# A change to a kernel

A Trainium2 kernel in Tile for eight cores. Each change is traced through the code before it is run; then its result is given, and at the end why.

## The reference

~~~python
import numpy as np
import jax
import jax.numpy as jnp
def _softmax(x, axis=-1):
    return jax.nn.softmax(x, axis=axis)
def _gelu(x):
    return jax.nn.gelu(x, approximate=True)
def _silu(x):
    return jax.nn.silu(x)
def _sigmoid(x):
    return jax.nn.sigmoid(x)
def _layernorm(x, axis=-1, eps=1e-5):
    m = jnp.mean(x, axis=axis, keepdims=True)
    v = jnp.var(x, axis=axis, keepdims=True)
    return (x - m) / jnp.sqrt(v + eps)
def _scatter_add(tgt, idx, src, axis=0):
    return tgt.at[idx].add(src)
def _segment_sum(src, seg, n):
    return jax.ops.segment_sum(src, seg, n)
kernel_name = 'mk_conv_seq_d1_conv_nchw512_a78a9c'
def setup_float32(seed: int = 0):
    np.random.seed(seed)
    _w = jnp.asarray
    def _rec_inputs():
        import jax
        import jax.numpy as jnp
        _gk = jax.random.key(0)
        x = -0.000125 + 0.9999 * jax.random.normal(jax.random.fold_in(_gk, 1), (4, 512, 128, 128), jnp.float32)
        return x
    x = _rec_inputs()
    def _L0_conv_setup():
        import jax, jax.numpy as jnp
        import numpy as np
        B, C, H, W = (4, 512, 128, 128)
        CQ = C // 8
        key = jax.random.key(0)
        ks = jax.random.split(key, 8)
        s = 0.05
        return {'x': jax.random.normal(ks[0], (B, C, H, W), jnp.float32), 'Wq': jax.random.normal(ks[1], (CQ, C), jnp.float32) * s, 'bq': jax.random.normal(ks[2], (CQ,), jnp.float32) * s, 'Wk': jax.random.normal(ks[3], (CQ, C), jnp.float32) * s, 'bk': jax.random.normal(ks[4], (CQ,), jnp.float32) * s, 'Wv': jax.random.normal(ks[5], (C, C), jnp.float32) * s, 'bv': jax.random.normal(ks[6], (C,), jnp.float32) * s, 'gamma': jax.random.uniform(ks[7], (1,), jnp.float32)}
    _L0_conv_all = _L0_conv_setup()
    _L0_conv_in = {k: v for k, v in _L0_conv_all.items() if k in ('Wq', 'bq', 'Wk', 'bk', 'Wv', 'bv', 'gamma', )}
    del _L0_conv_all
    return {
        "x": x,
        "L0_conv_Wq": _L0_conv_in["Wq"],
        "L0_conv_bq": _L0_conv_in["bq"],
        "L0_conv_Wk": _L0_conv_in["Wk"],
        "L0_conv_bk": _L0_conv_in["bk"],
        "L0_conv_Wv": _L0_conv_in["Wv"],
        "L0_conv_bv": _L0_conv_in["bv"],
        "L0_conv_gamma": _L0_conv_in["gamma"],
    }
def reference_float32(x, L0_conv_Wq, L0_conv_bq, L0_conv_Wk, L0_conv_bk, L0_conv_Wv, L0_conv_bv, L0_conv_gamma):
    import jax
    import jax.numpy as jnp
    def _L0_conv_ref(x, Wq, bq, Wk, bk, Wv, bv, gamma):
        import jax, jax.numpy as jnp
        import numpy as np
        B, C, H, W = (4, 512, 128, 128)
        CQ = C // 8
        q = jnp.einsum('oc,bchw->bohw', Wq, x) + bq[None, :, None, None]
        k = jnp.einsum('oc,bchw->bohw', Wk, x) + bk[None, :, None, None]
        v = jnp.einsum('oc,bchw->bohw', Wv, x) + bv[None, :, None, None]
        h = x.shape[2]
        energy_H = jnp.einsum('bchw,bciw->bhwi', q, k)
        diag = jnp.eye(h, dtype=bool)[:, None, :]
        energy_H = jnp.where(diag, -jnp.inf, energy_H)
        energy_W = jnp.einsum('bchw,bchj->bhwj', q, k)
        attn = jax.nn.softmax(jnp.concatenate([energy_H, energy_W], axis=-1), axis=-1)
        attn_H, attn_W = (attn[..., :h], attn[..., h:])
        out = jnp.einsum('bciw,bhwi->bchw', v, attn_H)
        out = out + jnp.einsum('bchj,bhwj->bchw', v, attn_W)
        return gamma[0] * out + x
    def _gn(v, G=32, eps=1e-5):
        B_, C_, H_, W_ = v.shape
        g = v.reshape(B_, G, C_ // G, H_, W_)
        m = jnp.mean(g, axis=(2, 3, 4), keepdims=True)
        s = jnp.var(g, axis=(2, 3, 4), keepdims=True)
        return ((g - m) / jnp.sqrt(s + eps)).reshape(v.shape)
    def _ln_c(v, eps=1e-6):
        m = jnp.mean(v, axis=1, keepdims=True)
        s = jnp.var(v, axis=1, keepdims=True)
        return (v - m) / jnp.sqrt(s + eps)
    def _ln_t(v, eps=1e-5):
        m = jnp.mean(v, axis=-1, keepdims=True)
        s = jnp.var(v, axis=-1, keepdims=True)
        return (v - m) / jnp.sqrt(s + eps)
    def _to_tokens(v):
        B_, C_, H_, W_ = v.shape
        return v.reshape(B_, C_, H_ * W_).transpose(0, 2, 1)
    def _from_tokens(t, like):
        B_, C_, H_, W_ = like.shape
        return t.transpose(0, 2, 1).reshape(B_, C_, H_, W_)
    x = _L0_conv_ref(x, L0_conv_Wq, L0_conv_bq, L0_conv_Wk, L0_conv_bk, L0_conv_Wv, L0_conv_bv, L0_conv_gamma)
    return x
_drawn_inputs = setup_float32
def setup_float32(seed=0):
    import zlib
    import numpy as np
    out = dict(_drawn_inputs(seed))
    spreads = {}
    factors = {}
    for name, (base, spread) in spreads.items():
        noise = np.random.default_rng([zlib.crc32(name.encode()), seed]).standard_normal(out[name].shape)
        drawn = base * np.exp(spread * noise) if base else spread * noise
        out[name] = jnp.asarray(drawn.astype(out[name].dtype))
    for name, factor in factors.items():
        out[name] = (out[name] * factor).astype(out[name].dtype)
    return out
def setup_inputs():
    return {k: jnp.asarray(v).astype(jnp.bfloat16) for k, v in setup_float32(0).items()}
def reference(**inputs):
    out = reference_float32(**{k: v.astype(jnp.float32) for k, v in inputs.items()})
    return jax.tree.map(lambda v: v.astype(jnp.bfloat16), out)
~~~

## The kernel

This version passes the check below.

~~~python
from concourse import bass, mybir
from concourse.libnrt import logical_to_physical_core_id, get_dma_mask_from_physical, PhysicalAddress
from concourse.masks import make_identity
BF = mybir.dt.bfloat16
F32 = mybir.dt.float32
ACTF = mybir.ActivationFunctionType
ALU = mybir.AluOpType
AX = mybir.AxisListType
GROUPS = [list(range(8))]
P = 128
def input_shard_spec():
    return {"x": (None, None, ("core_a", "core_b", "hbm"), None)}
def kernel(tc, ins, outs):
    nc = tc.nc
    x, out = ins["x"], outs[0]
    pid = nc.sync.partition_id()
    def gather(land, z, stream):
        with tc.collective(replica_groups=GROUPS, shared_outs=[land], sems=1,
                           stream=stream, alternate_barrier_sems=True) as cc:
            for arm in tc.SwitchCoreId([mybir.EngineType.Pool], n=256):
                r = arm.logical % 8
                me = arm.pa.phys
                def phys(s):
                    return logical_to_physical_core_id(arm.logical - r + s, arm.node_id_4) % 128
                if r == 0:
                    cc.wait_entry_barrier(synchronizes=[])
                    n = sum(get_dma_mask_from_physical(phys(s), me).bit_count() for s in range(1, 8))
                    cc.wait_inc(cc.sems[0], n, acquire=[land])
                else:
                    pa = PhysicalAddress.from_phys(phys(0))
                    cc.remote_dma(land[:, r - 1], z, remote_sem=cc.sems[0], pid=pa.pnc, routing_id=pa.rid,
                                  dma_engine_mask=get_dma_mask_from_physical(me, phys(0)))
    def alltoall(*moves):
        k = len(moves)
        dsts, srcs = [m[0] for m in moves], [m[1] for m in moves]
        swap = [len(d.shape) == 3 and d.shape[1] == 16 for d in dsts]
        pushed = nc.gpsimd.remote_dma_broadcast_local_sem_inc
        made = {}
        with tc.collective(replica_groups=GROUPS, shared_outs=dsts, shared_ins=srcs, sems=2 * k + 2, stream="x",
                           alternate_barrier_sems=True) as cc:
            landed, fetched, done, sent = cc.sems[:k], cc.sems[k:2 * k], cc.sems[2 * k], cc.sems[2 * k + 1]
            def transfers(m, to, mask, pnc, rid):
                key = (m, to, mask, pnc, rid)
                if key in made:
                    return made[key]
                d, s, _ = moves[m]
                engines = [e for e in range(16) if mask >> e & 1]
                def piece(a, b):
                    dst = bass.Dst(b) if rid is None else bass.Dst(b, rid=rid, pnc=pnc, write_sem=landed[m].sem)
                    return [bass.Src(a, pnc=pnc, read_sem=done.sem)], [dst]
                if swap[m]:
                    calls = []
                    for half in range(2):
                        lists = [[] for _ in engines]
                        for i in range(16):
                            p = 16 * to + i
                            lists[i % len(engines)] += [piece(s[p:p + 1, j], d[j:j + 1, i]) for j in range(8 * half, 8 * half + 8)]
                        calls.append([bass.RemoteDMATransfer(dma_engine_mask=1 << e, pieces=l) for e, l in zip(engines, lists)])
                else:
                    calls = [[bass.RemoteDMATransfer(dma_engine_mask=mask, pieces=[
                        piece(s[:, t, 256 * to:256 * to + 256], d[:, t, 0:256]) for t in range(2)])]]
                made[key] = calls
                return calls
            def n_fetch(mask):
                return [mask.bit_count() * (2 if w else 1) for w in swap]
            for arm in tc.SwitchCoreId([mybir.EngineType.Pool], n=256):
                r = arm.logical % 8
                me = arm.pa.phys
                def phys(s):
                    return logical_to_physical_core_id(arm.logical - r + s, arm.node_id_4) % 128
                if r == 0:
                    cc.wait_entry_barrier(synchronizes=[])
                    own = n_fetch(get_dma_mask_from_physical(phys(1), me))
                    reads = sum(own) + sum(sum(n_fetch(get_dma_mask_from_physical(phys(s), me))) for s in range(1, 8))
                    for m, d in enumerate(dsts):
                        cc.wait_inc(landed[m], 14 + own[m], acquire=[d])
                    cc.wait_inc(done, reads, acquire=[], acquire_for_writing=srcs)
                else:
                    pa = PhysicalAddress.from_phys(phys(0))
                    mask = get_dma_mask_from_physical(me, phys(0))
                    for m, (d, s, pat) in enumerate(moves):
                        cc.remote_dma_broadcast_einops(d, s, remote_sem=landed[m], rearrange=pat, local_sem=sent)
                    for m in range(k):
                        for call in transfers(m, r, mask, pa.pnc, None):
                            cc.remote_dma_fused(call, local_sem=fetched[m])
                        if r == 1:
                            for call in transfers(m, 0, mask, pa.pnc, pa.rid):
                                cc.remote_dma_fused(call, local_sem=sent)
                    n = n_fetch(mask)
                    for m, d in enumerate(dsts):
                        cc.wait_inc(landed[m], 14, acquire=[d])
                        cc.wait_inc(fetched[m], n[m], acquire=[d])
                    cc.wait_inc(sent, k * pushed + (sum(n) if r == 1 else 0), acquire=[], acquire_for_writing=srcs)
    with (
        tc.sbuf_pool(name="const", bufs=1) as cp,
        tc.sbuf_pool(name="xp", bufs=3) as xp,
        tc.sbuf_pool(name="vp", bufs=3) as vp,
        tc.sbuf_pool(name="dbl", bufs=2) as dp,
        tc.sbuf_pool(name="single", bufs=1) as sp,
        tc.sbuf_pool(name="small", bufs=2) as mp,
        tc.sbuf_pool(name="work", bufs=2) as wp,
        tc.sbuf_pool(name="land", bufs=2) as lp,
        tc.psum_pool(name="big", bufs=4) as pb,
        tc.psum_pool(name="pe", bufs=2) as pe,
        tc.psum_pool(name="pt", bufs=2) as pt,
    ):
        xt, vt, vot, oht, pr, pctt = {}, {}, {}, {}, {}, {}
        qkt = sp.tile([P, 2, 8, 16, 16], BF, name="qkt")
        qks, qkc = qkt[0:64], qkt[64:128]
        ident = cp.tile([P, P], BF, name="ident")
        negid = cp.tile([P, P], BF, name="negid")
        wqkT = cp.tile([P, 4, P], BF, name="wqkT")
        wvT = cp.tile([P, 4, 512], BF, name="wvT")
        bqk = cp.tile([P, 1], F32, name="bqk")
        gam = cp.tile([P, 1], F32, name="gam")
        gbv = cp.tile([P, 4], F32, name="gbv")
        bqkb = cp.tile([P, 1], BF, name="bqkb")
        gamb = cp.tile([P, 1], BF, name="gamb")
        bvb = cp.tile([P, 4], BF, name="bvb")
        def load_x(b):
            t = xp.tile([P, 2, 4, 1024], BF, name="xs")
            for G in range(2):
                for k in range(0, 4, 2):
                    nc.sync.dma_start(out=t[:, G, k:k + 2], in_=x[b, k * P:(k + 2) * P, 8 * G:8 * G + 8].rearrange("(k p) h w -> p k (h w)", p=P))
            xt[b] = t
        sa = vp.tile([P, 16, 256], BF, name="vrow")
        sb = vp.tile([P, 16, 256], BF, name="vrow")
        wqk = sb[:, 0:2].rearrange("p a c -> p (a c)")
        wv = sa[:].rearrange("p (m a) c -> p m (a c)", m=4)[:, :, 0:512]
        nc.scalar.dma_start(out=wqk[0:64], in_=ins["L0_conv_Wq"][:, :])
        nc.scalar.dma_start(out=wqk[64:128], in_=ins["L0_conv_Wk"][:, :])
        load_x(0)
        nc.scalar.dma_start(out=wv, in_=ins["L0_conv_Wv"].rearrange("(m p) c -> p m c", p=P))
        with nc.allow_non_contiguous_dma(reason="small"):
            nc.scalar.dma_start(out=bqkb[0:64], in_=ins["L0_conv_bq"].rearrange("(p o) -> p o", o=1))
            nc.scalar.dma_start(out=bqkb[64:128], in_=ins["L0_conv_bk"].rearrange("(p o) -> p o", o=1))
            nc.scalar.dma_start(out=bvb[:], in_=ins["L0_conv_bv"].rearrange("(m p) -> p m", p=P))
            nc.scalar.dma_start(out=gamb[:], in_=ins["L0_conv_gamma"].rearrange("(p o) -> p o", o=1).broadcast_to([P, 1]))
        make_identity(nc, ident[:])
        nc.vector.tensor_scalar_mul(negid[:], ident[:], -1e30)
        nc.vector.tensor_copy(bqk[:], bqkb[:])
        nc.vector.tensor_copy(gam[:], gamb[:])
        nc.vector.tensor_scalar(gbv[:], bvb[:], gam[:], None, op0=ALU.mult)
        tq = pt.tile([P, 4, P], BF, name="tps")
        for k in range(4):
            nc.tensor.transpose(tq[:, k], wqk[:, k * P:(k + 1) * P], ident[:])
        nc.vector.tensor_copy(wqkT[:], tq[:])
        for k in range(4):
            tv = pt.tile([P, 4, P], BF, name="tps")
            for m in range(4):
                nc.tensor.transpose(tv[:, m], wv[:, m, k * P:(k + 1) * P], ident[:])
            nc.vector.tensor_copy(wvT[:, k].rearrange("p (m c) -> p m c", m=4), tv[:])
        def qk_proj(b):
            xs = xt[b]
            qrow = sp.tile([64, 2048], BF, name="qrow")
            for g in range(4):
                ps = pb.tile([P, 512], F32, name="big")
                for k in range(4):
                    nc.tensor.matmul(ps[:], wqkT[:, k], xs[:, g // 2, k, (g % 2) * 512:(g % 2) * 512 + 512], start=(k == 0), stop=(k == 3))
                nc.scalar.activation(qrow[:, g * 512:(g + 1) * 512], ps[0:64], ACTF.Identity, bias=bqk[0:64])
                for t in range(2):
                    nc.vector.tensor_scalar(
                        qks[:, t, :, :, g * 4:(g + 1) * 4].rearrange("p s w h -> p h s w"),
                        ps[64 * t:64 * t + 64].rearrange("p (h s w) -> p h s w", h=4, s=8),
                        bqk[64 * t:64 * t + 64], None, op0=ALU.add)
            pr[b] = [qrow]
        def v_proj(u):
            b, f = u // 2, u % 2
            xs = xt[b]
            vt[u] = vp.tile([P, 16, 256], BF, name="vrow")
            for h2 in range(8):
                ps = pb.tile([P, 2, 256], F32, name="big")
                for i in range(2):
                    h = 2 * h2 + i
                    for k in range(4):
                        nc.tensor.matmul(ps[:, i], xs[:, h // 8, k, (h % 8) * P:(h % 8 + 1) * P], wvT[:, k, 256 * f:256 * f + 256],
                                         start=(k == 0), stop=(k == 3))
                nc.scalar.activation(vt[u][:, 2 * h2:2 * h2 + 2], ps[:], ACTF.Copy, scale=gam[:])
        def mv_qk():
            return (qkc.rearrange("p t r w h -> p t (r w h)"), qks.rearrange("p t r w h -> p t (r w h)"),
                    "R p t (S e) -> S p t (R e)")
        def mv_v(u):
            vot[u] = dp.tile([P, 16, 256], BF, name="vo")
            return (vot[u][:], vt[u][:], "R (S w) h c -> S (R h) w c")
        def mv_o(u):
            oht[u] = dp.tile([P, 16, 256], BF, name="ohr")
            return (oht[u][:], vot[u][:], "R (S h) w c -> S (R w) h c")
        def mv_st(b):
            sr = mp.tile([P, 16, 4], BF, name="sr")
            pr[b].append(sr)
            return (sr[:], pr[b][2][:], "R (S h) w c -> S (R w) h c")
        def col_weights(b):
            pct = sp.tile([P, 16, P], BF, name="pct")
            sc = mp.tile([P, 16, 4], BF, name="sc")
            lh = mp.tile([P, 16], F32, name="lh")
            nc.vector.memset(sc[:, :, 3:4], 0.0)
            for g in range(4):
                qcg = wp.tile([P, 4, 8, 16], BF, name="qcg")[64:128]
                nc.vector.tensor_copy(qcg, qkc[:, 0, :, 4 * g:4 * g + 4, :].rearrange("p r w h -> p w r h"))
                e = pe.tile([P, 4, P], F32, name="e")
                nc.tensor.matmul(e[:], negid[:], ident[:].unsqueeze(1).broadcast_to([P, 4, P]), start=True, stop=False)
                for i in range(4):
                    w = 4 * g + i
                    nc.tensor.matmul(e[:, i], qcg[:, i].rearrange("p r h -> p (r h)"), qkc[:, 1, :, w, :], start=False, stop=(i == 3))
                nc.vector.tensor_reduce(sc[:, 4 * g:4 * g + 4, 0], e[:], axis=AX.X, op=ALU.max, negate=True)
                pc = wp.tile([P, 4, P], BF, name="pc")
                for i in range(4):
                    w = 4 * g + i
                    nc.scalar.activation(pc[:, i], e[:, i], ACTF.Exp, bias=sc[:, w, 0:1], accum_out=lh[:, w:w + 1])
                tp = pt.tile([P, 4, P], BF, name="tps")
                for i in range(4):
                    nc.tensor.transpose(tp[:, i], pc[:, i], ident[:])
                nc.scalar.copy(pct[:, 4 * g:4 * g + 4], tp[:])
            nc.vector.tensor_copy(sc[:, :, 1], lh[:])
            nc.vector.tensor_tensor(sc[:, :, 2], lh[:], sc[:, :, 1], op=ALU.subtract)
            pr[b] += [pct, sc]
        def row_weights(b):
            qrow = pr[b][0]
            prow = sp.tile([P, 16, P], BF, name="prow")
            nmw = mp.tile([P, 16], F32, name="nmw")
            lw = mp.tile([P, 16], F32, name="lw")
            for g in range(4):
                e = pe.tile([P, 4, P], F32, name="e")
                for i in range(4):
                    h = 4 * g + i
                    kr = qks[:, 1, :, :, h].rearrange("p s w -> p (s w)")
                    nc.tensor.matmul(e[:, i], qrow[:, h * P:(h + 1) * P], kr, start=True, stop=True)
                nc.vector.tensor_reduce(nmw[:, 4 * g:4 * g + 4], e[:], axis=AX.X, op=ALU.max, negate=True)
                for i in range(4):
                    h = 4 * g + i
                    nc.scalar.activation(prow[:, h], e[:, i], ACTF.Exp, bias=nmw[:, h:h + 1], accum_out=lw[:, h:h + 1])
            pr[b] += [prow, nmw, lw]
        def column(u):
            pct, vo = pctt.get(u // 2) or pr[u // 2][1], vot[u]
            for w2 in range(8):
                ps = pb.tile([P, 2, 256], F32, name="big")
                for i in range(2):
                    w = 2 * w2 + i
                    nc.tensor.matmul(ps[:, i], pct[:, w], vo[:, w], start=True, stop=True)
                if w2 % 4 != 3:
                    nc.scalar.copy(vo[:, 2 * w2:2 * w2 + 2], ps[:])
                else:
                    nc.vector.tensor_copy(vo[:, 2 * w2:2 * w2 + 2], ps[:])
        def combine(b):
            _, _, _, sr, prow, nmw, lw = pr[b]
            lhr = mp.tile([P, 16], F32, name="lhr")
            nm = mp.tile([P, 16], F32, name="nm")
            ab = mp.tile([P, 2, 16], F32, name="ab")
            den = mp.tile([P, 2, 16], F32, name="den")
            rl = mp.tile([P, 16], F32, name="rl")
            nmr = sr[:, :, 0]
            nc.vector.tensor_tensor(lhr[:], sr[:, :, 1], sr[:, :, 2], op=ALU.add)
            nc.vector.tensor_tensor(nm[:], nmr, nmw[:], op=ALU.min)
            nc.vector.tensor_tensor(ab[:, 0], nm[:], nmr, op=ALU.subtract)
            nc.vector.tensor_tensor(ab[:, 1], nm[:], nmw[:], op=ALU.subtract)
            nc.scalar.activation(ab[:], ab[:], ACTF.Exp)
            nc.vector.tensor_tensor(den[:, 0], ab[:, 0], lhr[:], op=ALU.mult)
            nc.vector.tensor_tensor(den[:, 1], ab[:, 1], lw[:], op=ALU.mult)
            nc.vector.tensor_tensor(rl[:], den[:, 0], den[:, 1], op=ALU.add)
            nc.vector.reciprocal(rl[:], rl[:])
            nc.vector.tensor_tensor(ab[:], ab[:], rl[:].unsqueeze(1).broadcast_to([P, 2, 16]), op=ALU.mult)
            dg = sp.tile([P, 16, P], BF, name="dg")
            pwt = sp.tile([P, 16, P], BF, name="pwt")
            for g in range(4):
                tp = pt.tile([P, 4, P], BF, name="tps")
                for i in range(4):
                    h = 4 * g + i
                    nc.vector.tensor_scalar(prow[:, h], prow[:, h], ab[:, 1, h:h + 1], None, op0=ALU.mult)
                    nc.vector.tensor_scalar(dg[:, h], ident[:], ab[:, 0, h:h + 1], None, op0=ALU.mult)
                    nc.tensor.transpose(tp[:, i], prow[:, h], ident[:])
                nc.scalar.copy(pwt[:, 4 * g:4 * g + 4], tp[:])
            pctt[b] = pr[b][1]
            pr[b] = (dg, pwt)
        def final(u, G):
            b, f = u // 2, u % 2
            ohr, xs, vrow = oht[u], xt[b], vt[u]
            dg, pwt = pr[b]
            for g in (2 * G, 2 * G + 1):
                for m in range(2):
                    ps = pb.tile([P, 512], F32, name="big")
                    for i in range(4):
                        h = 4 * g + i
                        nc.tensor.matmul(ps[:, i * P:(i + 1) * P], vrow[:, h, m * P:(m + 1) * P], pwt[:, h], start=True, stop=False)
                        nc.tensor.matmul(ps[:, i * P:(i + 1) * P], ohr[:, h, m * P:(m + 1) * P], dg[:, h], start=False, stop=True)
                    k = 2 * f + m
                    xv = xs[:, G, k, (g % 2) * 512:(g % 2) * 512 + 512]
                    nc.vector.scalar_tensor_tensor(xv, ps[:], gbv[:, k:k + 1], xv, op0=ALU.add, op1=ALU.add)
        def emit(u, G):
            b, f = u // 2, u % 2
            zs = xt[b][:, G, 2 * f:2 * f + 2]
            land = lp.tile([P, 7, 2, 1024], BF, name="land")
            gather(land[:], zs, f"z{G}")
            ov = out[b, 256 * f:256 * f + 256].rearrange("(k p) h w -> p k (h w)", p=P)
            for r in range(8):
                o = r * 2048 + G * 1024
                nc.sync.dma_start(out=ov[:, :, o:o + 1024], in_=zs if r == 0 else land[:, r - 1], cond=(pid == 0), cond_hint=True)
        qk_proj(0)
        alltoall(mv_qk())
        load_x(1)
        v_proj(0)
        alltoall(mv_v(0))
        load_x(2)
        v_proj(1)
        col_weights(0)
        alltoall(mv_v(1), mv_st(0))
        row_weights(0)
        column(0)
        alltoall(mv_o(0))
        for u in range(8):
            b, f = u // 2, u % 2
            if u + 2 < 8:
                if f == 0:
                    qk_proj(b + 1)
                    v_proj(u + 2)
                    alltoall(mv_qk(), mv_v(u + 2))
                else:
                    v_proj(u + 2)
                    col_weights(b + 1)
                    alltoall(mv_v(u + 2), mv_st(b + 1))
                    row_weights(b + 1)
            if f == 0:
                combine(b)
            final(u, 0)
            emit(u, 0)
            final(u, 1)
            if u + 1 < 8:
                column(u + 1)
                alltoall(mv_o(u + 1))
            emit(u, 1)
            if u == 1:
                load_x(3)
~~~

## The check

Each version is built for the chip and then run in the instruction-level simulator with its race detector on. The run must end, and the outputs must be finite and agree with the reference within bounds. A version can fail by a data race, a semaphore race, a deadlock, NaN or inf, wrong values, a read of memory that it has not written, or a refusal by the build. The simulator fills memory that was never written with NaN and refuses most reads of bytes that still belong to an earlier tile. Tile gives a tile its slot at its first write; tiles of one tag take their slots in the order in which the code first writes them, while other ready work may be reordered; a deadlock over slots is found when the kernel is built. The race detector takes semaphore waits and drains, with what follows from them, as order. Queue order serves between TensorE's matmuls and transposes, except in the row-tile case below; on another engine it does not order a compute instruction's write after an earlier compute instruction's read, whatever the distance. It also counts as data races, when nothing orders them, two engines on one PSUM bank and 32-partition quadrant, reads included; two matmuls from different row tiles of one tiling mode into one bank and quadrant; and two Pool instructions in which different Q7 cores both read or both write the same 16 partitions, the cores being counted from each operand's start partition. A wait on an engine's compute instruction covers its earlier compute instructions. Most reads of SBUF or PSUM bytes last written under another tensor's name are refused, padding included.

## Change 1, to the kernel above

~~~diff
--- before.py
+++ after.py
@@ -30,14 +30,16 @@
                     pa = PhysicalAddress.from_phys(phys(0))
                     cc.remote_dma(land[:, r - 1], z, remote_sem=cc.sems[0], pid=pa.pnc, routing_id=pa.rid,
                                   dma_engine_mask=get_dma_mask_from_physical(me, phys(0)))
+    made_any = []
     def alltoall(*moves):
         k = len(moves)
         dsts, srcs = [m[0] for m in moves], [m[1] for m in moves]
         swap = [len(d.shape) == 3 and d.shape[1] == 16 for d in dsts]
         pushed = nc.gpsimd.remote_dma_broadcast_local_sem_inc
         made = {}
-        with tc.collective(replica_groups=GROUPS, shared_outs=dsts, shared_ins=srcs, sems=2 * k + 2, stream="x",
+        with tc.collective(replica_groups=GROUPS, shared_outs=dsts, shared_ins=srcs, sems=2 * k + 2 if made_any else 60, stream="x",
                            alternate_barrier_sems=True) as cc:
+            made_any.append(1)
             landed, fetched, done, sent = cc.sems[:k], cc.sems[k:2 * k], cc.sems[2 * k], cc.sems[2 * k + 1]
             def transfers(m, to, mask, pnc, rid):
                 key = (m, to, mask, pnc, rid)
@@ -123,10 +125,10 @@
                 for k in range(0, 4, 2):
                     nc.sync.dma_start(out=t[:, G, k:k + 2], in_=x[b, k * P:(k + 2) * P, 8 * G:8 * G + 8].rearrange("(k p) h w -> p k (h w)", p=P))
             xt[b] = t
-        sa = vp.tile([P, 16, 256], BF, name="vrow")
-        sb = vp.tile([P, 16, 256], BF, name="vrow")
-        wqk = sb[:, 0:2].rearrange("p a c -> p (a c)")
-        wv = sa[:].rearrange("p (m a) c -> p m (a c)", m=4)[:, :, 0:512]
+        sa = vp.tile([P, 2, 16 * P], BF, name="vrow")
+        sb = vp.tile([P, 2, 16 * P], BF, name="vrow")
+        wqk = sb[:, 0, 0:512]
+        wv = sa[:, 0].rearrange("p (m c) -> p m c", m=4)
         nc.scalar.dma_start(out=wqk[0:64], in_=ins["L0_conv_Wq"][:, :])
         nc.scalar.dma_start(out=wqk[64:128], in_=ins["L0_conv_Wk"][:, :])
         load_x(0)
@@ -150,6 +152,16 @@
             for m in range(4):
                 nc.tensor.transpose(tv[:, m], wv[:, m, k * P:(k + 1) * P], ident[:])
             nc.vector.tensor_copy(wvT[:, k].rearrange("p (m c) -> p m c", m=4), tv[:])
+        units = [(0, 0, 128), (0, 128, 128), (0, 256, 256)] + [(b, 256 * f, 256) for b in range(1, 4) for f in range(2)]
+        halves = {}
+        def unit_tile(pool, name, u):
+            if u == 1:
+                t = halves[name]
+            else:
+                t = halves[name] = pool.tile([P, 2, 16 * P], BF, name=name)
+            if u < 2:
+                return t[:, u].rearrange("p (h c) -> p h c", h=16)
+            return t[:].rearrange("p a f -> p (a f)").rearrange("p (h c) -> p h c", h=16)
         def qk_proj(b):
             xs = xt[b]
             qrow = sp.tile([64, 2048], BF, name="qrow")
@@ -164,27 +176,28 @@
                         ps[64 * t:64 * t + 64].rearrange("p (h s w) -> p h s w", h=4, s=8),
                         bqk[64 * t:64 * t + 64], None, op0=ALU.add)
             pr[b] = [qrow]
-        def v_proj(u):
-            b, f = u // 2, u % 2
-            xs = xt[b]
-            vt[u] = vp.tile([P, 16, 256], BF, name="vrow")
-            for h2 in range(8):
-                ps = pb.tile([P, 2, 256], F32, name="big")
-                for i in range(2):
-                    h = 2 * h2 + i
+        def v_proj(u, G):
+            b, c0, W = units[u]
+            xs, n = xt[b], 512 // W
+            if G == 0:
+                vt[u] = unit_tile(vp, "vrow", u)
+            for hg in range(8 * G // n, 8 * (G + 1) // n):
+                ps = pb.tile([P, n, W], F32, name="big")
+                for i in range(n):
+                    h = n * hg + i
                     for k in range(4):
-                        nc.tensor.matmul(ps[:, i], xs[:, h // 8, k, (h % 8) * P:(h % 8 + 1) * P], wvT[:, k, 256 * f:256 * f + 256],
+                        nc.tensor.matmul(ps[:, i], xs[:, h // 8, k, (h % 8) * P:(h % 8 + 1) * P], wvT[:, k, c0:c0 + W],
                                          start=(k == 0), stop=(k == 3))
-                nc.scalar.activation(vt[u][:, 2 * h2:2 * h2 + 2], ps[:], ACTF.Copy, scale=gam[:])
+                nc.scalar.activation(vt[u][:, n * hg:n * hg + n], ps[:], ACTF.Copy, scale=gam[:])
         def mv_qk():
             return (qkc.rearrange("p t r w h -> p t (r w h)"), qks.rearrange("p t r w h -> p t (r w h)"),
                     "R p t (S e) -> S p t (R e)")
         def mv_v(u):
-            vot[u] = dp.tile([P, 16, 256], BF, name="vo")
-            return (vot[u][:], vt[u][:], "R (S w) h c -> S (R h) w c")
+            vot[u] = unit_tile(dp, "vo", u)
+            return (vot[u], vt[u], "R (S w) h c -> S (R h) w c")
         def mv_o(u):
-            oht[u] = dp.tile([P, 16, 256], BF, name="ohr")
-            return (oht[u][:], vot[u][:], "R (S h) w c -> S (R w) h c")
+            oht[u] = unit_tile(dp, "ohr", u)
+            return (oht[u], vot[u], "R (S h) w c -> S (R w) h c")
         def mv_st(b):
             sr = mp.tile([P, 16, 4], BF, name="sr")
             pr[b].append(sr)
@@ -231,16 +244,17 @@
                     nc.scalar.activation(prow[:, h], e[:, i], ACTF.Exp, bias=nmw[:, h:h + 1], accum_out=lw[:, h:h + 1])
             pr[b] += [prow, nmw, lw]
         def column(u):
-            pct, vo = pctt.get(u // 2) or pr[u // 2][1], vot[u]
-            for w2 in range(8):
-                ps = pb.tile([P, 2, 256], F32, name="big")
-                for i in range(2):
-                    w = 2 * w2 + i
+            b, c0, W = units[u]
+            pct, vo, n = pctt.get(b) or pr[b][1], vot[u], 512 // W
+            for wg in range(16 // n):
+                ps = pb.tile([P, n, W], F32, name="big")
+                for i in range(n):
+                    w = n * wg + i
                     nc.tensor.matmul(ps[:, i], pct[:, w], vo[:, w], start=True, stop=True)
-                if w2 % 4 != 3:
-                    nc.scalar.copy(vo[:, 2 * w2:2 * w2 + 2], ps[:])
+                if wg % 4 != 3:
+                    nc.scalar.copy(vo[:, n * wg:n * wg + n], ps[:])
                 else:
-                    nc.vector.tensor_copy(vo[:, 2 * w2:2 * w2 + 2], ps[:])
+                    nc.vector.tensor_copy(vo[:, n * wg:n * wg + n], ps[:])
         def combine(b):
             _, _, _, sr, prow, nmw, lw = pr[b]
             lhr = mp.tile([P, 16], F32, name="lhr")
@@ -272,60 +286,83 @@
             pctt[b] = pr[b][1]
             pr[b] = (dg, pwt)
         def final(u, G):
-            b, f = u // 2, u % 2
+            b, c0, W = units[u]
             ohr, xs, vrow = oht[u], xt[b], vt[u]
             dg, pwt = pr[b]
             for g in (2 * G, 2 * G + 1):
-                for m in range(2):
+                for m in range(W // P):
                     ps = pb.tile([P, 512], F32, name="big")
                     for i in range(4):
                         h = 4 * g + i
                         nc.tensor.matmul(ps[:, i * P:(i + 1) * P], vrow[:, h, m * P:(m + 1) * P], pwt[:, h], start=True, stop=False)
                         nc.tensor.matmul(ps[:, i * P:(i + 1) * P], ohr[:, h, m * P:(m + 1) * P], dg[:, h], start=False, stop=True)
-                    k = 2 * f + m
+                    k = c0 // P + m
                     xv = xs[:, G, k, (g % 2) * 512:(g % 2) * 512 + 512]
                     nc.vector.scalar_tensor_tensor(xv, ps[:], gbv[:, k:k + 1], xv, op0=ALU.add, op1=ALU.add)
+            emit(u, G)
         def emit(u, G):
-            b, f = u // 2, u % 2
-            zs = xt[b][:, G, 2 * f:2 * f + 2]
-            land = lp.tile([P, 7, 2, 1024], BF, name="land")
-            gather(land[:], zs, f"z{G}")
-            ov = out[b, 256 * f:256 * f + 256].rearrange("(k p) h w -> p k (h w)", p=P)
+            b, c0, W = units[u]
+            nk = W // P
+            zs = xt[b][:, G, c0 // P:c0 // P + nk]
+            if G == 0:
+                land = lp.tile([P, 7, 2048], BF, name="land")[:, :, 0:nk * 1024].rearrange("p r (k f) -> p r k f", k=nk)
+            else:
+                land = nc.dram_tensor(f"land{u}", [7, P, nk, 1024], BF).ap().rearrange("r p k f -> p r k f")
+            gather(land, zs, f"z{G}")
+            ov = out[b, c0:c0 + W].rearrange("(k p) h w -> p k (h w)", p=P)
             for r in range(8):
                 o = r * 2048 + G * 1024
                 nc.sync.dma_start(out=ov[:, :, o:o + 1024], in_=zs if r == 0 else land[:, r - 1], cond=(pid == 0), cond_hint=True)
+        def V(u):
+            v_proj(u, 0)
+            v_proj(u, 1)
+        def F(u):
+            final(u, 0)
+            final(u, 1)
         qk_proj(0)
         alltoall(mv_qk())
         load_x(1)
-        v_proj(0)
+        V(0)
         alltoall(mv_v(0))
         load_x(2)
-        v_proj(1)
+        V(1)
         col_weights(0)
         alltoall(mv_v(1), mv_st(0))
         row_weights(0)
         column(0)
         alltoall(mv_o(0))
-        for u in range(8):
-            b, f = u // 2, u % 2
-            if u + 2 < 8:
-                if f == 0:
-                    qk_proj(b + 1)
-                    v_proj(u + 2)
-                    alltoall(mv_qk(), mv_v(u + 2))
-                else:
-                    v_proj(u + 2)
-                    col_weights(b + 1)
-                    alltoall(mv_v(u + 2), mv_st(b + 1))
-                    row_weights(b + 1)
-            if f == 0:
-                combine(b)
-            final(u, 0)
-            emit(u, 0)
-            final(u, 1)
-            if u + 1 < 8:
-                column(u + 1)
-                alltoall(mv_o(u + 1))
-            emit(u, 1)
-            if u == 1:
-                load_x(3)
+        v_proj(2, 0)
+        combine(0)
+        F(0)
+        column(1)
+        alltoall(mv_o(1))
+        v_proj(2, 1)
+        alltoall(mv_v(2))
+        F(1)
+        qk_proj(1)
+        alltoall(mv_qk())
+        column(2)
+        alltoall(mv_o(2))
+        V(3)
+        alltoall(mv_v(3))
+        F(2)
+        load_x(3)
+        for b in range(1, 4):
+            u = 2 * b + 1
+            col_weights(b)
+            V(u + 1)
+            alltoall(mv_v(u + 1), mv_st(b))
+            row_weights(b)
+            column(u)
+            alltoall(mv_o(u))
+            combine(b)
+            if b < 3:
+                qk_proj(b + 1)
+                alltoall(mv_qk())
+            F(u)
+            column(u + 1)
+            alltoall(mv_o(u + 1))
+            if b < 3:
+                V(u + 2)
+                alltoall(mv_v(u + 2))
+            F(u + 1)
~~~

### Trace

1. The diff, hunk by hunk.
- `made_any`: the first `alltoall` asks for 60 semaphores on stream "x"; later ones ask for `2 * k + 2`.
- `sa`, `sb`: same 8192 bytes per partition, shape [P, 2, 2048], tag "vrow"; `wqk` and `wv` use half 0.
- `units`, `halves`, `unit_tile`: nine units. Units 0 and 1 are 128 channels each and share one tile per tag; the rest are 256 channels.
- `v_proj(u, G)`: half of the rows per call; the "big" bank is cut into `n` by `W`.
- `mv_v`, `mv_o`, `column`, `final`: same work through `units[u]`; `final` now calls `emit`.
- `emit`: G=0 lands in the SBUF tag "land"; G=1 lands in a DRAM tensor `land{u}`.
- Driver: a new call order, with V and F helpers.

2. Semaphores. The first call is `alltoall(mv_qk())` with k=1, which uses indices `cc.sems[0]` to `cc.sems[3]` of 60. Later calls with k=2 ask for six. The Trainium skill gives 256 semaphores per core, of which some are reserved, and 60 alone does not exceed that. How a stream hands them out lies in unprinted builder code. The wait counts are unchanged: `14 + own[m]` and `14`. `swap` is still true for [P, 16, 128], since `d.shape[1] == 16`, so `n_fetch` still counts two calls.

3. Staging. `wv = sa[:, 0].rearrange("p (m c) -> p m c", m=4)` gives [P, 4, 512], which the Wv load fills entirely. `wqk` is [P, 512], filled by the 0:64 and 64:128 loads. Every byte that the transposes read is written under the tile's own name. Closed.

4. Shared halves. Can `halves[name]` be overwritten before unit 1 takes it? For "vrow" the order is V(0), V(1), v_proj(2, 0). For "vo" it is mv_v(0), mv_v(1), mv_v(2). For "ohr" it is mv_o(0), mv_o(1), mv_o(2). Each name is asked for by u=1 before u=2. Half u covers 2048 elements, viewed as 16 x 128. Writes to half 1 do not touch half 0. Closed.

5. PSUM. For W=128, n=4: a tile is [P, 4, 128] F32, which is 2048 bytes, one bank. `v_proj(0, 0)` runs hg 0 and 1 and `v_proj(0, 1)` runs 2 and 3. For W=256, n=2: hg 0..3, then 4..7. Each group ends its four k matmuls before the next `start`, which clears bits and not data. `column` with n=4 runs wg 0..3 and covers w 0..15. Closed.

6. Slots. "vrow", three: sa, sb, U01; U2 takes sa's, U3 sb's, U4 U01's. F(1) comes before V(4). U5 takes U2's after F(2), U6 takes U3's after F(3), U7 U4's after F(4), U8 U5's after F(5). "vo", two: U3 takes U01's after alltoall(mv_o(1)), and U4 takes U2's after alltoall(mv_o(2)). "ohr": U3 reuses U01's after F(1), U4 reuses U2's after F(2). "xs": `load_x(3)` takes xt[0]'s slot and is written after F(2). No request precedes the last reader of the slot it needs.

7. Single buffers. `pct` for b=1 is written in col_weights(1), after column(2). `prow` is rewritten by row_weights(1) after combine(0). `dg` and `pwt` are rewritten by combine(1) after F(2). `qks` and `qrow` are rewritten by qk_proj(1) after row_weights(0); `qkc` for b=1 arrives after col_weights(0). In the loop, qk_proj(b+1) follows row_weights(b) and col_weights(b). `pr[b]` holds seven items when combine unpacks it. column(1) finds `pctt[0]` since combine(0) has run.

8. Landing in DRAM. `land` is viewed as [P, 7, nk, 1024], so `land[:, r - 1]` is [P, nk, 1024], matching `zs` for nk 1 or 2. Names land0 to land8 are distinct, so no tensor is reused. Core 0 reads slots 0..6 after `acquire=[land]`; other cores skip the reads by `cond=(pid == 0)`. A DMA may write HBM. Whether the collective's helper accepts a plain DRAM tensor as `shared_outs` is not printed, so this stays a small build risk.

9. Coverage. F(0), F(1), F(2) give b=0 channels 0:128, 128:256, 256:512; the loop gives F(3) to F(8), both halves of b=1..3. The offsets `r * 2048 + G * 1024` are as before. No output is missed.

10. x in place. `final` writes `xv = xs[:, G, k, ...]` through `scalar_tensor_tensor(xv, ps[:], gbv..., xv)`, replacing x by the output. `v_proj` reads `xs[:, h // 8, k, ...]` for all k in 0..3. Does every v_proj of a batch precede the first `final` of that batch?
- b=1: V(3) precedes F(3); in the loop V(4) precedes F(3) as well. Good.
- b=2: V(5) is issued at the end of iteration b=1 and V(6) in b=2 before F(5). Good.
- b=3: V(7) and V(8) precede F(7). Good.
- b=0: V(0) and V(1) precede F(0). Unit 2 is `(0, 256, 256)`, also b=0. The order is `v_proj(2, 0)`, `combine(0)`, `F(0)`, `column(1)`, `alltoall(mv_o(1))`, `v_proj(2, 1)`.

11. That last call by hand. F(0) runs final(0, 0) and final(0, 1). With c0=0 and W=128, m is only 0 and k=0. final(0, 1) takes g=2 and 3 and writes `xs[:, 1, 0, 0:512]` and `xs[:, 1, 0, 512:1024]`: all of G=1, channel block 0. Then `v_proj(2, 1)` runs hg 4..7, h 8..15, and reads `xs[:, 1, k, ...]` for k=0..3. At k=0 it reads the finished output for channels 0..127 instead of x. `v_proj(2, 0)` reads only G=0 and came before, so it is right. Tile keeps program order for this read after write, so every schedule reads the changed block; there is no race here, only a wrong value.

12. Does another copy of x serve? `xs = xt[b]` with b=0 is the same tile, and load_x(0) runs once. No second copy exists.

13. Size. The error in v is Wv (std 0.05) over 128 channels times the added term gamma·attention + gamma·bv. Wq·x has std about 1.1 over 64 terms, so energies have std near 10 and the softmax is peaked; the attention output is of order 1. The error in v is about 0.05·√128 ≈ 0.57 times gamma times that, and gamma scales it again on output. It enters rows 8..15 of each core's 16 rows for channels 256..511 of batch 0, and through the column sums all rows of that part. Gamma is a uniform draw whose value is not printed; unless it is small, the errors are tenths against an output of order 1. Values remain finite.

14. Weighing. The semaphore request and the DRAM landing rest on unseen builder code and show no printed fault. Slots and orders close in steps 6 and 7. The certain fault is step 11: `v_proj(2, 1)` after `F(0)` reads x already overwritten, on every schedule. The forecast is a run that ends with finite, wrong values in batch 0, channels 256 to 511.

Verdict before the run: it gives wrong values (chance of passing: 6 in 100).

### Result

The version gave wrong values.

~~~text
AssertionError: relative error 2.440927e-02 > 2e-2
assert 0.024409274838027933 < 0.02
~~~

## Trying a fix

Step 11 found this fault: `v_proj(2, 1)` reads channel block 0 after `final(0, 1)` rewrote it. The message's 2.440927e-02 against 2e-2 is the resulting wrong-value error. The read must come before `final(0, 1)`; placing it after `final(0, 0)` keeps the interleaving.

~~~diff
--- before.py
+++ after.py
@@ -334,8 +334,9 @@
         v_proj(2, 0)
         combine(0)
-        F(0)
+        final(0, 0)
+        v_proj(2, 1)
+        final(0, 1)
         column(1)
         alltoall(mv_o(1))
-        v_proj(2, 1)
         alltoall(mv_v(2))
         F(1)
~~~

`final(0, 0)` writes only G=0, and `v_proj(2, 1)` reads only G=1, which is still x there. The tile `vt[2]` already has its slot, and no new buffer or semaphore is asked for. Every other `v_proj` and `qk_proj` precedes the first `final` of its batch. The remaining risk is a second fault behind the comparison, since the error stood only slightly above the bound; the printed code shows none, so a pass is likely. Chance of passing: 92 in 100.

The patched version passed the check.

The run confirms the order `final(0, 0)`, `v_proj(2, 1)`, `final(0, 1)`: with it the outputs agree with the reference, though the patched version was not run on a chip. The patch cures the fault by reading G=1 before its overwrite, and adds no wait to the code. It gives up the place of `v_proj(2, 1)` after `alltoall(mv_o(1))`; a call directly after `v_proj(2, 0)` would also serve.

## Why change 1 failed

The rule comes from the code's data flow: an input that is overwritten in place has to be read first by every consumer of its old value, and Tile keeps the order in which the code writes the read and the write. In the earlier kernel the in-place write of batch 0 was safe because `v_proj(0)` and `v_proj(1)` both precede `final(0, 0)`. A chip would read the same overwritten block (not run).

The trace in hindsight. The forecast was right, by the right cause. Step 11 decided it, after step 10 listed the order; step 12 ruled out a second copy. Step 6's "U2 takes sa's, U3 sb's" is not shown: `sb` is written first, through `wqk`, so by order of first write the pairing could be the other way round; nothing turns on it, since only the setup transposes read either tile. Step 13's "the errors are tenths against an output of order 1" is an estimate that the step itself makes depend on gamma, which is not printed; the message gives only one overall error, which neither confirms nor refutes it. The runs settle the doubts of steps 2 and 8: the build accepted 60 semaphores and the DRAM `land{u}`, and the patched version passes with both.

To carry over. When a schedule puts other work ahead of a projection or of a part of it, check whether that work writes in place to what the projection still has to read, over every contraction block and not only the unit's own output channels.
